# A change to a kernel

A Trainium2 kernel in raw Bass for eight cores. Each change is traced through the code before it is run; then its result is given, and at the end why.

## The inputs

From the reference program:

~~~python
kernel_name = 'mk_conv_preact_d1_conv_nchw64_92bac9'
_drawn_inputs = setup_inputs
def setup_inputs(seed: int = 0):
    np.random.seed(seed)
    _w = jnp.asarray
    def _rec_inputs():
        import jax
        import jax.numpy as jnp
        _gk = jax.random.key(seed)
        x = -0.000125 + 0.9999 * jax.random.normal(jax.random.fold_in(_gk, 1), (8, 64, 256, 256), jnp.float32)
        return x
    x = _rec_inputs()
    def _L0_conv_setup():
        import jax, jax.numpy as jnp
        import numpy as np
        P = 4
        key = jax.random.key(seed)
        k = jax.random.split(key, 6)
        B, C, H, W, HID = (8, 64, 256, 256, 256)
        return {'x': jax.random.normal(k[0], (B, C, H, W), dtype=jnp.float32), 'w1': jax.random.normal(k[1], (HID, C), dtype=jnp.float32) * 0.05, 'b1': jax.random.normal(k[2], (HID,), dtype=jnp.float32) * 0.05, 'w2': jax.random.normal(k[3], (C, HID), dtype=jnp.float32) * 0.05, 'b2': jax.random.normal(k[4], (C,), dtype=jnp.float32) * 0.05, 'cweight': jax.random.normal(k[5], (P, P // 2 + 1, C, 2), dtype=jnp.float32)}
    _L0_conv_all = _L0_conv_setup()
    _L0_conv_in = {k: v for k, v in _L0_conv_all.items() if k in ('w1', 'b1', 'w2', 'b2', 'cweight', )}
    del _L0_conv_all
    return {
        "x": x,
        "L0_conv_w1": _L0_conv_in["w1"],
        "L0_conv_b1": _L0_conv_in["b1"],
        "L0_conv_w2": _L0_conv_in["w2"],
        "L0_conv_b2": _L0_conv_in["b2"],
        "L0_conv_cweight": _L0_conv_in["cweight"],
    }
def setup_inputs(seed=0):
    import zlib
    import numpy as np
    out = dict(_drawn_inputs(seed))
    spreads = {}
    factors = {}
    for name, (base, spread) in spreads.items():
        noise = np.random.default_rng([zlib.crc32(name.encode()), seed]).standard_normal(out[name].shape)
        drawn = base * np.exp(spread * noise) if base else spread * noise
        out[name] = jnp.asarray(drawn.astype(out[name].dtype))
    for name, factor in factors.items():
        out[name] = (out[name] * factor).astype(out[name].dtype)
    return out
~~~

## The kernel

This version passes the check below.

~~~python
from contextlib import ExitStack
import numpy as np
import concourse.bass as bass
from concourse import mybir
F32 = mybir.dt.float32
F32R = mybir.dt.float32r
ALU = mybir.AluOpType
ACT = mybir.ActivationFunctionType
B, C, H, W, HID = 8, 64, 256, 256, 256
CORES = B
PATCH = 4
POS = PATCH * PATCH
EPS = 1e-5
P = 128
SETS = HID // C
NI = 2
CW = 512
CHUNKS = H // PATCH
SQ = 32
BLK = CW // SQ
CH, CL = C // SQ, SQ
QUARTERS = P // SQ
BATCHES = (32, 16)
BURSTS = [(sum(BATCHES[:b]), chunks, cl, CW // (chunks * BLK)) for b, chunks in enumerate(BATCHES)
          for cl in range(0, CL, QUARTERS * CW // (chunks * BLK))]
IN_BURSTS = len(BURSTS) * NI
SMALL = 8
N = SMALL * BLK
HALVES = 2
PART = 2 * CW // N
SMALLS = [(first, cl) for first in range(sum(BATCHES), CHUNKS, SMALL) for cl in range(0, CL, PART)]
GROUPS = IN_BURSTS + len(SMALLS)
LAST = GROUPS - 1
FIRST_LAST = LAST + 1 - CL // PART
EVERY = CHUNKS // GROUPS
RING = 4
SUMS = 8
BURST_PAIRS = range(16, 28)
STAT = 6
FREQS = PATCH * (PATCH // 2 + 1) * 2 * 2
SEL = CH * 2
PARTS = (HID, SETS * C, SETS, 1, SEL, CL, P, POS)
TRIPLE = 3
HALF_CHUNK = STAT // TRIPLE
MARKS = (32, 48, 56)
PIECES = [4] * 15 + [2, 1, 1]
LOADS = [(sum(PIECES[:n]), chunks) for n, chunks in enumerate(PIECES)]
PACED = 24
IDLE = 2
IDLE_MEAN = 3
IDLE_CENTRED = 1
STEPS = 2
TWO = 2
COUPLES = CHUNKS // TWO
AHEAD = 2
LAG = 2
Y_IN_Z = range(1, 16, 2)
KEPT = 6
IN_FLIGHT = 4
def filter_tables():
    alpha = np.zeros((CH, FREQS, NI, CH, POS, 2))
    beta = np.zeros((CH, FREQS, POS))
    r, s = np.divmod(np.arange(POS), PATCH)
    f = 0
    for u in range(PATCH):
        for v in range(PATCH // 2 + 1):
            angle = 2 * np.pi * (u * r + v * s) / PATCH
            k = (2 if v == 1 else 1) / POS
            cos, sin = np.round(np.cos(angle)), np.round(np.sin(angle))
            for one, two in ((cos, cos), (sin, sin), (-cos, sin), (sin, cos)):
                for ch in range(CH):
                    alpha[ch, f, :, ch] = k * one[None, :, None]
                    beta[ch, f] = two
                f += 1
    return alpha.reshape(CH * FREQS, P), beta.reshape(CH * FREQS, POS)
def selections():
    _, ch, _, p = np.indices((NI, CH, POS, 2)).reshape(4, P)
    return np.stack([(ch == a) & (p == b) for a in range(CH) for b in range(2)], axis=1)
def program(nc, x, xo, smalls, out):
    ctx = ExitStack()
    with ctx:
        def sb(name, shape, dt=F32):
            return ctx.enter_context(nc.sbuf_tensor(name, shape, dt))
        def ps(name, shape):
            return ctx.enter_context(nc.psum_tensor(name, shape, F32))
        def sem(name):
            return ctx.enter_context(nc.semaphore(name))
        image = sb("image", [P, CHUNKS, CW])
        hid = sb("hid", [P, KEPT, NI, CW])
        ysb = sb("ysb", [P, 2, TWO, CW])
        sums = sb("sums", [P, RING, CH, CW])
        wconv = sb("wconv", [P, CL, C])
        small = sb("small", [P, sum(PARTS)])
        w1scaled = sb("w1scaled", [P, HID])
        scaled = sb("scaled", [CH * FREQS, CL, POS])
        stats = sb("stats", [P, CHUNKS * HALF_CHUNK, TRIPLE])
        members = sb("members", [P, NI * 2, TRIPLE])
        group = sb("group", [P, 2])
        early = sb("early", [P, 2])
        nmean = sb("nmean", [P, 1])
        var = sb("var", [P, 1])
        rstd = sb("rstd", [P, 1])
        nhalf = sb("nhalf", [P, 1])
        spare = sb("spare", [P, 1])
        ends = [sum(PARTS[:n + 1]) for n in range(len(PARTS))]
        w1, w2, b1, b2, sel, cw, alpha, beta = (small[:, e - n:e] for e, n in zip(ends, PARTS))
        w2 = w2.rearrange("p (s c) -> p s c", s=SETS)
        cw, alpha, beta = (t[0:CH * FREQS] for t in (cw, alpha, beta))
        hps = ps("hps", [P, 2, NI, CW])
        yps = ps("yps", [P, TWO, CW])
        zps = ps("zps", [P, NI, CW])
        small_in = sem("small_in")
        x_in = [sem(f"x_in{n}") for n in range(IN_FLIGHT)]
        xo_in = [sem(f"xo_in{n}") for n in range(SUMS)]
        x_out = [sem(f"x_out{n}") for n in range(SUMS)]
        scaled_ready = sem("scaled_ready")
        taps_ready = sem("taps_ready")
        wconv_ready = sem("wconv_ready")
        counted = sem("counted")
        nmean_ready = sem("nmean_ready")
        var_ready = sem("var_ready")
        rstd_ready = sem("rstd_ready")
        nhalf_ready = sem("nhalf_ready")
        centred = sem("centred")
        w1_scaled = sem("w1_scaled")
        mm1_done = sem("mm1_done")
        gelu_done = sem("gelu_done")
        mm2_done = sem("mm2_done")
        ycopied = sem("ycopied")
        transposed = sem("transposed")
        z_ready = sem("z_ready")
        z_added = sem("z_added")
        def turned(c):
            return image[:, c].rearrange("p (l b) -> p b l", b=BLK)
        def channel(first, chunks, l, rows):
            return image[rows, first:first + chunks, l * BLK:(l + 1) * BLK]
        def h_of(u):
            return zps[:] if u == LAG else hps[:, (u if u < LAG else u - 1) % 2]
        def y_of(j):
            return zps[:] if j in Y_IN_Z else yps[:]
        def z_of(n):
            if n < IN_BURSTS:
                return (yps, zps)[n % NI][:]
            return (hps[:, 0], hps[:, 1], yps[:], zps[:])[n - FIRST_LAST] if n >= FIRST_LAST else zps[:]
        def sum_of(n):
            first = (n - IN_BURSTS) * EVERY
            return sums[:, n % RING] if n < IN_BURSTS else image[:, first:first + EVERY]
        block = ctx.enter_context(nc.Block())
        @block.sync
        def _(sp):
            def load(piece):
                first, chunks = LOADS[piece]
                of = slice(first, first + chunks)
                sp.dma_start(image[:, of], x[:, of]).then_inc(x_in[piece % IN_FLIGHT], 16)
            def load_sums(n):
                sp.dma_start(sum_of(n), xo[:, n]).then_inc(xo_in[n % SUMS], 16)
            for piece in range(IN_FLIGHT):
                load(piece)
            for piece in range(IN_FLIGHT, len(LOADS)):
                sp.wait_ge(x_in[piece % IN_FLIGHT], 16 * (piece // IN_FLIGHT))
                load(piece)
            for n in range(RING):
                load_sums(n)
            for n in range(LAST):
                sp.wait_ge(z_added, n + 1)
                sp.dma_start(out[:, n], sum_of(n)).then_inc(x_out[n % SUMS], 16)
                if 1 <= n <= IN_BURSTS - RING:
                    sp.wait_ge(x_out[(n - 1) % SUMS], 16 * ((n - 1) // SUMS + 1))
                    load_sums(n - 1 + RING)
                if IN_BURSTS - SUMS <= n < GROUPS - SUMS:
                    load_sums(n + SUMS)
            for ch in range(CH):
                sp.wait_ge(z_added, LAST + 1 + ch)
                sp.dma_start(out[:, LAST, ch], sum_of(LAST)[:, ch]).then_inc(x_out[LAST % SUMS], 16)
            for k in range(SUMS):
                sp.wait_ge(x_out[k], 16 * ((LAST + 1) // SUMS + (CH - 1 if k == LAST % SUMS else 0)))
        @block.gpsimd
        def _(pool):
            pool.wait_ge(small_in, 16)
            nc.gpsimd.tensor_tensor(scaled[:], cw.unsqueeze(2).broadcast_to([CH * FREQS, CL, POS]),
                                    beta.unsqueeze(1).broadcast_to([CH * FREQS, CL, POS]),
                                    ALU.mult).then_inc(scaled_ready, 1)
            pool.wait_ge(nhalf_ready, 1)
            pool.wait_ge(var_ready, 1)
            nc.gpsimd.tensor_tensor(rstd[:], var[:], nhalf[:], ALU.pow).then_inc(rstd_ready, 1)
        @block.scalar
        def _(act):
            def gelu(u):
                act.wait_ge(mm1_done, u + 1)
                nc.scalar.activation(hid[:, u % KEPT], h_of(u), ACT.Gelu,
                                     bias=b1[:, u % SETS:u % SETS + 1]).then_inc(gelu_done, 1)
            def copy_y(j):
                act.wait_ge(mm2_done, j + 1)
                if j >= 2:
                    act.wait_ge(transposed, TWO * (j - 1))
                if j < COUPLES - 1:
                    nc.scalar.activation(ysb[:, j % 2], y_of(j), ACT.Identity,
                                         bias=b2[:, 0:1]).then_inc(ycopied, TWO)
                else:
                    for a in range(TWO):
                        nc.scalar.activation(ysb[:, j % 2, a], yps[:, a], ACT.Identity,
                                             bias=b2[:, 0:1]).then_inc(ycopied, 1)
            act.dma_start(small[:], smalls).then_inc(small_in, 16)
            act.wait_ge(nhalf_ready, 1)
            nc.scalar.activation(spare[:], nhalf[:], ACT.Gelu)
            act.wait_ge(small_in, 16)
            act.wait_ge(taps_ready, 1)
            taps = zps[:, 0].rearrange("p (l o) -> p l o", o=POS)
            places = wconv[:].rearrange("p l (a o q) -> p a q l o", a=CH, o=POS)
            for n in range(SEL):
                last = nc.scalar.activation(places[:, n // 2, n % 2], taps, ACT.Copy, scale=sel[:, n:n + 1])
            last.then_inc(wconv_ready, 1)
            for u in range(LAG):
                gelu(u)
            for u in range(LAG, SETS * (BURST_PAIRS[0] + 1) + LAG):
                gelu(u)
                j, s = divmod(u - LAG, SETS)
                if s == SETS - 1:
                    copy_y(j)
            for j in BURST_PAIRS:
                for u in range(SETS * j + 6, SETS * j + 10):
                    gelu(u)
                copy_y(j + 1)
            for u in range(SETS * BURST_PAIRS[-1] + 10, COUPLES * SETS + LAG):
                if u < COUPLES * SETS:
                    gelu(u)
                j, s = divmod(u - LAG, SETS)
                if s == SETS - 1:
                    copy_y(j)
        @block.vector
        def _(dve):
            V = nc.vector
            def gather(out, first, chunks):
                behind = HALF_CHUNK * (first + chunks)
                from_ = HALF_CHUNK * first - (1 if first else 0)
                dve.drain()
                done = V.bn_aggr(out, stats[:, from_:behind].rearrange("p u s -> p (u s)"))
                if first + chunks == CHUNKS:
                    done.then_inc(counted, 1)
                dve.drain()
            def condense(first, mark):
                gather(early[:], first, mark - first)
                triple = stats[:, HALF_CHUNK * mark - 1]
                V.memset(triple[:, 0:1], mark * CW)
                V.tensor_copy(triple[:, 1:2], early[:, 0:1])
                V.tensor_scalar(triple[:, 2:3], early[:, 1:2], mark * CW, None, ALU.mult)
            def moments():
                gather(members[:, 0, 1:], MARKS[-1], CHUNKS - MARKS[-1])
                V.tensor_copy(members[0:C, 1], members[C:P, 0])
                V.tensor_copy(members[C:P, 1], members[0:C, 0])
                dve.drain()
                V.stream_shuffle(members[:, NI:], members[:, 0:NI],
                                 [m ^ 1 for m in range(32)]).then_inc(counted, 1)
                dve.drain()
                V.bn_aggr(group[:], members[:].rearrange("p u s -> p (u s)"))
                dve.drain()
                V.tensor_scalar(var[:], group[:, 1:2], EPS, None, ALU.add).then_inc(var_ready, 1)
                V.tensor_scalar(nmean[:], group[:, 0:1], -1.0, None, ALU.mult).then_inc(nmean_ready, 1)
            def centre(j):
                for c in range(TWO * j, TWO * j + TWO):
                    V.tensor_scalar(image[:, c], image[:, c], nmean[:], None, ALU.add).then_inc(centred, 1)
            def transpose(j, a):
                dve.wait_ge(ycopied, TWO * j + a + 1)
                V.transpose(turned(TWO * j + a), ysb[:, j % 2, a]).then_inc(transposed, 1)
            def add_x(n):
                dve.wait_ge(z_ready, n // NI + 1 if n < IN_BURSTS else n + 1 - IN_BURSTS // NI)
                dve.wait_ge(xo_in[n % SUMS], 16 * (n // SUMS + 1))
                part = sum_of(n)
                if n < LAST:
                    V.tensor_tensor(part, z_of(n), part, ALU.add).then_inc(z_added, 1)
                else:
                    for i in range(NI):
                        V.tensor_tensor(part[:, i], z_of(n)[:, i], part[:, i], ALU.add).then_inc(z_added, 1)
            V.memset(nhalf[:], -0.5).then_inc(nhalf_ready, 1)
            V.memset(members[:, :, 0:1], 1.0)
            for piece, (first, chunks) in enumerate(LOADS):
                if first in MARKS:
                    condense(max((0, *(m for m in MARKS if m < first))), first)
                dve.wait_ge(x_in[piece % IN_FLIGHT], 16 * (piece // IN_FLIGHT + 1))
                for c in range(first, first + chunks):
                    done = V.bn_stats(stats[:, HALF_CHUNK * c:HALF_CHUNK * (c + 1)], image[:, c])
                    if c >= CHUNKS - PACED:
                        done.then_inc(counted, 1)
            moments()
            dve.wait_ge(nmean_ready, 1)
            centre(0)
            dve.wait_ge(rstd_ready, 1)
            V.tensor_scalar(w1scaled[:, 0:C], w1[:, 0:C], rstd[:], None, ALU.mult).then_inc(w1_scaled, 1)
            V.tensor_scalar(w1scaled[:, C:], w1[:, C:], rstd[:], None, ALU.mult).then_inc(w1_scaled, 1)
            for j in range(1, AHEAD):
                centre(j)
            for j in range(COUPLES):
                n = IN_BURSTS + j - BURST_PAIRS[-1] - 2
                if IN_BURSTS <= n:
                    add_x(n)
                if j + AHEAD < COUPLES:
                    centre(j + AHEAD)
                transpose(j, 0)
                if j in BURST_PAIRS:
                    k = BURST_PAIRS.index(j)
                    add_x(NI * k)
                    add_x(NI * k + 1)
                transpose(j, 1)
            for n in range(FIRST_LAST - 1, GROUPS):
                add_x(n)
        @block.tensor
        def _(pe):
            T = nc.tensor
            def tiles():
                for i in range(NI):
                    for a in range(TWO):
                        h = i if a == 0 else 1 - i
                        yield a, i, h, slice(i * C, (i + 1) * C), slice(h * C, (h + 1) * C)
            def mm1(u):
                j, s = divmod(u, SETS)
                if s == 0:
                    pe.wait_ge(centred, TWO * (j + 1))
                if u < 2:
                    pe.wait_ge(w1_scaled, u + 1)
                if u > LAG:
                    pe.wait_ge(gelu_done, u - (2 if u <= 2 * LAG else 1))
                h = h_of(u)
                for a, i, _, own, there in tiles():
                    last = T.matmul(h[there, i], w1scaled[own, s * C:(s + 1) * C], image[own, TWO * j + a],
                                    start=True, stop=True)
                last.then_inc(mm1_done, 1)
            def mm2(u):
                j, s = divmod(u, SETS)
                pe.wait_ge(gelu_done, u + 1)
                if j > 1 and s == 0:
                    pe.wait_ge(ycopied, TWO * (j if j > Y_IN_Z[-1] + 1 else j - 1))
                if j - 1 in BURST_PAIRS and s == 0:
                    pe.wait_ge(z_added, NI * BURST_PAIRS.index(j - 1) + 1)
                y = y_of(j)
                for a, i, h, own, there in tiles():
                    last = T.matmul(y[own, h], w2[there, s], hid[there, u % KEPT, i],
                                    start=s == 0, stop=s == SETS - 1)
                if s == SETS - 1:
                    last.then_inc(mm2_done, 1)
            def convolve_burst(k, j):
                first, chunks, cl, fours = BURSTS[k]
                n = chunks * BLK
                pe.wait_ge(transposed, first + chunks)
                pe.wait_ge(ycopied, TWO * (j + 1))
                if k:
                    pe.wait_ge(z_added, NI * k)
                for m in range(fours):
                    for q in range(QUARTERS):
                        l = cl + m * QUARTERS + q
                        for row in range(QUARTERS):
                            i, ch = divmod(row, CH)
                            rows = slice(row * SQ, (row + 1) * SQ)
                            last = T.matmul(z_of(NI * k + i)[q * SQ:(q + 1) * SQ, ch, m * n:(m + 1) * n],
                                            wconv[rows, l, ch * SQ:(ch + 1) * SQ],
                                            channel(first, chunks, l, rows), start=True, stop=True)
                last.then_inc(z_ready, 1)
            def convolve(n):
                first, cl = SMALLS[n - IN_BURSTS]
                pe.wait_ge(transposed, first + SMALL)
                if n < FIRST_LAST:
                    pe.wait_ge(z_added, n)
                if n == LAST:
                    pe.wait_ge(z_added, FIRST_LAST)
                for j in range(PART):
                    m, h = divmod(j, HALVES)
                    for i in range(NI):
                        rows = slice(i * C, (i + 1) * C)
                        last = T.matmul(z_of(n)[h * C:(h + 1) * C, i, m * N:(m + 1) * N], wconv[rows, cl + j],
                                        channel(first, SMALL, cl + j, rows), start=True, stop=True)
                last.then_inc(z_ready, 1)
            pe.wait_ge(small_in, 16)
            pe.wait_ge(scaled_ready, 1)
            T.matmul(zps[:, 0], alpha, scaled[:].rearrange("p l o -> p (l o)"),
                     start=True, stop=True).then_inc(taps_ready, 1)
            def idle(products):
                for _ in range(products):
                    T.matmul(hps[:, 0, 0, 0:P], wconv[:, 0:2].rearrange("p l c -> p (l c)"),
                             wconv[:, 2:4].rearrange("p l c -> p (l c)"), start=True, stop=True)
            pe.wait_ge(wconv_ready, 1)
            for c in range(PACED):
                pe.wait_ge(counted, c + 1)
                idle(IDLE)
            for step in range(STEPS):
                pe.wait_ge(counted, PACED + step + 1)
                idle(IDLE)
            pe.wait_ge(nmean_ready, 1)
            idle(IDLE_MEAN)
            for c in range(TWO):
                pe.wait_ge(centred, c + 1)
                idle(IDLE_CENTRED)
            for u in range(LAG):
                mm1(u)
            for u in range(LAG, SETS * (BURST_PAIRS[0] + 1) + LAG):
                mm1(u)
                mm2(u - LAG)
            for j in BURST_PAIRS:
                first = SETS * j + 6
                mm1(first)
                mm1(first + 1)
                convolve_burst(BURST_PAIRS.index(j), j)
                mm1(first + 2)
                mm1(first + 3)
                for v in range(SETS * (j + 1), SETS * (j + 2)):
                    mm2(v)
            n = IN_BURSTS
            convolve(n)
            for u in range(SETS * BURST_PAIRS[-1] + 10, COUPLES * SETS + LAG):
                if u < COUPLES * SETS:
                    mm1(u)
                mm2(u - LAG)
                if (u - LAG) % SETS == SETS - 1:
                    n += 1
                    convolve(n)
            pe.wait_ge(ycopied, CHUNKS)
            for n in range(FIRST_LAST, GROUPS):
                convolve(n)
def kernel(x, L0_conv_w1, L0_conv_b1, L0_conv_w2, L0_conv_b2, L0_conv_cweight):
    import concourse.bacc as bacc
    from concourse.bass_utils import run_bass_kernel_spmd
    w1t = np.asarray(L0_conv_w1).T
    alphas, betas = filter_tables()
    by_freq = np.asarray(L0_conv_cweight).reshape(PATCH, PATCH // 2 + 1, CH, CL, 2).transpose(2, 0, 1, 4, 3)
    small = [
        np.concatenate([w1t] * NI),
        np.concatenate([np.asarray(L0_conv_w2).T.reshape(SETS, C, C).transpose(1, 0, 2).reshape(C, SETS * C)] * NI),
        np.concatenate([np.asarray(L0_conv_b1).reshape(SETS, C).T] * NI),
        np.concatenate([np.asarray(L0_conv_b2)] * NI)[:, None],
        selections(),
        np.repeat(by_freq.reshape(CH * FREQS // 2, CL), 2, axis=0),
        alphas,
        betas,
    ]
    smalls = np.zeros((P, sum(PARTS)), np.float32)
    for n, a in enumerate(small):
        smalls[:len(a), sum(PARTS[:n]):sum(PARTS[:n + 1])] = a
    tiled = np.asarray(x).reshape(B, CH, CL, CHUNKS, PATCH, NI, BLK, 2, PATCH)
    placed = tiled.transpose(0, 5, 1, 2, 3, 6, 4, 8, 7).reshape(B, P, CHUNKS, CW)
    crossed = tiled.copy()
    crossed[:, :, :, :, :, 1] = tiled[:, :, :, np.arange(CHUNKS) ^ 1][:, :, :, :, :, 1]
    onto = np.empty((B, P, GROUPS, CH, CW), np.float32)
    for k, (first, chunks, cl, fours) in enumerate(BURSTS):
        part = crossed[:, :, cl:cl + QUARTERS * fours, first:first + chunks]
        part = part.reshape(B, CH, fours, QUARTERS, chunks, PATCH, NI, BLK, 2, PATCH)
        onto[:, :, NI * k:NI * (k + 1)] = part.transpose(0, 3, 5, 9, 8, 6, 1, 2, 4, 7).reshape(B, P, NI, CH, CW)
    for n, (first, cl) in enumerate(SMALLS, IN_BURSTS):
        part = crossed[:, :, cl:cl + PART, first:first + SMALL]
        part = part.reshape(B, CH, PART // HALVES, HALVES, SMALL, PATCH, NI, BLK, 2, PATCH)
        onto[:, :, n] = part.transpose(0, 3, 1, 5, 9, 8, 6, 2, 4, 7).reshape(B, P, NI, CW)
    maps = [{"x": np.ascontiguousarray(placed[b]), "xo": np.ascontiguousarray(onto[b]), "smalls": smalls} for b in range(B)]
    nc = bacc.Bacc("TRN2", target_bir_lowering=False, num_devices=CORES)
    args = [nc.dram_tensor(name, a.shape, mybir.dt.from_np(a.dtype), kind="ExternalInput").ap()
            for name, a in maps[0].items()]
    out = nc.dram_tensor("out", (P, GROUPS, CH, CW), F32, kind="ExternalOutput").ap()
    program(nc, *args, out)
    result = run_bass_kernel_spmd(nc, maps, core_ids=list(range(CORES)))
    sums = np.stack([core["out"] for core in result.results])
    crossed = np.empty_like(tiled)
    for k, (first, chunks, cl, fours) in enumerate(BURSTS):
        part = sums[:, :, NI * k:NI * (k + 1)].reshape(B, QUARTERS, PATCH, PATCH, 2, NI, CH, fours, chunks, BLK)
        crossed[:, :, cl:cl + QUARTERS * fours, first:first + chunks] = part.transpose(
            0, 6, 7, 1, 8, 2, 5, 9, 4, 3).reshape(B, CH, QUARTERS * fours, chunks, PATCH, NI, BLK, 2, PATCH)
    for n, (first, cl) in enumerate(SMALLS, IN_BURSTS):
        part = sums[:, :, n].reshape(B, HALVES, CH, PATCH, PATCH, 2, NI, PART // HALVES, SMALL, BLK)
        crossed[:, :, cl:cl + PART, first:first + SMALL] = part.transpose(
            0, 2, 7, 1, 8, 3, 6, 9, 5, 4).reshape(B, CH, PART, SMALL, PATCH, NI, BLK, 2, PATCH)
    result = crossed.copy()
    result[:, :, :, :, :, 1] = crossed[:, :, :, np.arange(CHUNKS) ^ 1][:, :, :, :, :, 1]
    return result.reshape(B, C, H, W)
~~~

## The check

Each version is built for the chip and then run in the instruction-level simulator with its race detector on. The run must end, and the outputs must be finite and agree with the reference within bounds. A version can fail by a data race, a semaphore race, a deadlock, NaN or inf, wrong values, a read of memory that it has not written, or a refusal by the build. The simulator fills memory that was never written with NaN and refuses most reads of bytes that still belong to an earlier tile.

## Change 1, to the kernel above

~~~diff
--- before.py
+++ after.py
@@ -161,19 +161,12 @@
                 load(piece)
             for n in range(RING):
                 load_sums(n)
-            for n in range(LAST):
-                sp.wait_ge(z_added, n + 1)
-                sp.dma_start(out[:, n], sum_of(n)).then_inc(x_out[n % SUMS], 16)
-                if 1 <= n <= IN_BURSTS - RING:
-                    sp.wait_ge(x_out[(n - 1) % SUMS], 16 * ((n - 1) // SUMS + 1))
-                    load_sums(n - 1 + RING)
-                if IN_BURSTS - SUMS <= n < GROUPS - SUMS:
+            for n in range(IN_BURSTS):
+                sp.wait_ge(x_out[n % SUMS], 16 * (n // SUMS + 1))
+                if n < IN_BURSTS - RING:
+                    load_sums(n + RING)
+                if n >= IN_BURSTS - SUMS:
                     load_sums(n + SUMS)
-            for ch in range(CH):
-                sp.wait_ge(z_added, LAST + 1 + ch)
-                sp.dma_start(out[:, LAST, ch], sum_of(LAST)[:, ch]).then_inc(x_out[LAST % SUMS], 16)
-            for k in range(SUMS):
-                sp.wait_ge(x_out[k], 16 * ((LAST + 1) // SUMS + (CH - 1 if k == LAST % SUMS else 0)))
         @block.gpsimd
         def _(pool):
             pool.wait_ge(small_in, 16)
@@ -183,6 +176,14 @@
             pool.wait_ge(nhalf_ready, 1)
             pool.wait_ge(var_ready, 1)
             nc.gpsimd.tensor_tensor(rstd[:], var[:], nhalf[:], ALU.pow).then_inc(rstd_ready, 1)
+            for n in range(LAST):
+                pool.wait_ge(z_added, n + 1)
+                pool.dma_start(out[:, n], sum_of(n)).then_inc(x_out[n % SUMS], 16)
+            for ch in range(CH):
+                pool.wait_ge(z_added, LAST + 1 + ch)
+                pool.dma_start(out[:, LAST, ch], sum_of(LAST)[:, ch]).then_inc(x_out[LAST % SUMS], 16)
+            for k in range(SUMS):
+                pool.wait_ge(x_out[k], 16 * ((LAST + 1) // SUMS + (CH - 1 if k == LAST % SUMS else 0)))
         @block.scalar
         def _(act):
             def gelu(u):
~~~

### Trace

1. The diff, hunk by hunk.
   - SP hunk: the store loop over `range(LAST)`, the two `CH` stores and the closing `x_out` waits leave SP. A loop over `range(IN_BURSTS)` remains; it waits on `x_out[n % SUMS]` and calls `load_sums(n + RING)` and `load_sums(n + SUMS)`. Buffers touched: `sums` and the first chunks of `image`. Semaphores: `x_out`, `xo_in`.
   - Pool hunk: after the `ALU.pow` instruction come the 31 stores, the two half stores of the last group and the final waits, all issued from `pool`. Semaphores: `z_added`, `x_out`.

2. Constants. The batch of 32 chunks gives `fours` 1 and a step of 4, so 8 bursts. The batch of 16 gives `fours` 2 and a step of 8, so 4 bursts. `IN_BURSTS` = 24. `SMALLS` has 2 × 4 = 8 entries, so `GROUPS` = 32, `LAST` = 31, `FIRST_LAST` = 28, `EVERY` = 2. Groups 0 to 23 use `sums[:, n % 4]`; groups 24 to 31 use `image` chunks 2(n−24) and the next, that is chunks 0 to 15.

3. Is every load still issued exactly once? The old ring condition `1 <= n <= 20` loaded n+3, that is 4 to 23. The new condition `n < IN_BURSTS - RING` is n = 0..19 and loads n+4, again 4 to 23. The old `16 <= n < 24` loaded 24 to 31; the new `n >= 16` inside a 24-trip loop loads the same. Groups 0 to 3 come from the untouched loop before. The set is unchanged.

4. Slot reuse in `sums`. Trip 0: SP waits `x_out[0] >= 16`, then loads group 4 into slot 0. That 16 comes from store 0, so its read of slot 0 has completed. Trip 10: `x_out[2] >= 32` covers stores 2 and 10; group 14 goes into slot 2, which store 10 read. Trip 19: `x_out[3] >= 48` covers stores 3, 11 and 19; group 23 goes into slot 3. The DVE write of that slot precedes the store through `pool.wait_ge(z_added, n + 1)`, so both hazards are covered.

5. Removed waits: SP no longer waits on `z_added` at all. Does the load into `image` still follow the readers there? Trip 16 loads group 24 into chunks 0 and 1, after `x_out[0] >= 48`. The third 16 comes from store 16, which Pool issues after `z_added >= 17`. `add_x(16)` waited `z_ready >= 9`, the increment of burst 8's last matmul. The Trainium skill's TensorE page states that matmuls start and complete in program order, so bursts 0 to 7, the readers of chunks 0 to 31, have finished. Earlier mm1 reads of those chunks precede them on the same queue, and the transposes into them were awaited by `pe.wait_ge(transposed, first + chunks)`. The order now runs through a store's completion and is later than before. Trip 23 loads group 31 into chunks 14 and 15 behind the same chain.

6. Can `x_out` be met by a mixture of two stores in flight? Pool issues stores without waiting for earlier ones, so this is a real question: the skill's DMA page warns that two DMAs sharing one semaphore can fill a count early. `x_out[0]` serves stores 0, 8, 16, 24. Store 8 needs `z_added >= 9`, hence `add_x(8)`, which waits on `xo_in[0] >= 32`, hence load 8. SP issues load 8 in trip 4, after its trip 0 wait `x_out[0] >= 16`. Store 8 therefore cannot start before store 0 completes and SP's wait passes. In general, for n up to 15, load n+8 belongs to trip n+4. For n = 16 to 23 load n+8 belongs to trip n itself, after its wait. Store 31's two halves likewise follow load 31 in trip 23, after `x_out[7] >= 48`.

7. The two half stores do share `x_out[7]` in flight, but the only wait on that stretch is for the full total. Stores 7, 15, 23 and two halves give 5 × 16 = 80; the wait computes 16 × (32 // 8 + 1) = 80. For k = 0 to 6 there are four stores and a wait of 64. All outputs have landed when Pool ends.

8. `xo_in` sharing. Load n+8 increments the semaphore that `add_x(n)` waits on. For n+8 ≤ 23 it is issued after store n+4 completed, so `z_added` had reached n+5 and DVE's wait for n was passed. For 24 to 31 it is issued after store n completed, with the same result. No two loads of one residue are in flight together.

9. Deadlock. Pool's stores stand behind `small_in`, `nhalf_ready` and `var_ready`, all produced without any store. `add_x(0..3)` needs only the four early loads. Thereafter load n+4 needs store n, which needs `add_x(n)`, an earlier add. Load 24 needs store 16, and load 31 needs store 23; DVE reaches `add_x(24)` only after adds 0 to 23, so nothing points forward. SP reaches trip 16 having issued loads up to 19, so add 16 is fed; trip 16 issues load 20 before load 24. PE waits on `z_added` exactly as before. No cycle appears.

10. Legality on Pool. The stores move fp32 from SBUF to DRAM, with no cast and no transpose and no PSUM operand, so the software queue permits them. Each covers 128 partitions with one 4 KiB run (2 KiB for the halves), few descriptors. Its descriptor rings use the 16 KiB carveout; the tensors add up to about 195,900 bytes of about 212,800, so the carveout is clear. `sum_of`, `out`, `x_out` and `z_added` are all names of `program`. Port locking against DVE, which the skill's SBUF page describes, delays descriptors but does not reorder data.

11. Weighing. No compute or address changed, and the stores carry the same data. The riskiest new access is the load of later groups into `image` and `sums` by SP, whose only guard is now Pool's store completion. It is closed by `sp.wait_ge(x_out[n % SUMS], 16 * (n // SUMS + 1))` together with `pool.wait_ge(z_added, n + 1)`. The residual risk is shared counting on `x_out`, closed by the load chain of step 6. The forecast is a pass.

Verdict before the run: it passes the check (chance of passing: 92 in 100).

### Result

The version passed the check. It also gave the right result on a Trainium2 chip.

## Why change 1 passed

A near version failed with a data race:

~~~text
RaceCondition: Single-core race (core 0)
READ(image) without proper synchronization with prior op WRITE(image) that updates xo_in0 to 64, but this READ only waited on xo_in0 >= 32. The prior op is SDMA packets on HWDGE queue of SP (qSPDynamicHW) engines 0,1,2,3,4,5,6,7,8,9,10,11,12,13,14,15 (#35 on engine 0).
Prior Instruction I-114 :  SP DMACopy out=[dt.float32@image_set:[[32768, 128], [1, 1024]]] in=[dt.float32@xo_set+24576:[[32768, 128], [1, 1024]]] queue=qSPDynamicHW mode=Copy oob_is_err=True cce_op=AluOpType.bypass single_packet=False ant_dge_precooked=True  update:S[xo_in0]+=16
[cut]
~~~

From that version to this one:

~~~diff
--- before.py
+++ after.py
@@ -162,9 +162,10 @@
             for n in range(RING):
                 load_sums(n)
-            for n in range(IN_BURSTS - RING):
+            for n in range(IN_BURSTS):
                 sp.wait_ge(x_out[n % SUMS], 16 * (n // SUMS + 1))
-                load_sums(n + RING)
-                if n + RING >= IN_BURSTS - SUMS:
-                    load_sums(n + RING + SUMS)
+                if n < IN_BURSTS - RING:
+                    load_sums(n + RING)
+                if n >= IN_BURSTS - SUMS:
+                    load_sums(n + SUMS)
         @block.gpsimd
         def _(pool):
~~~

The easiest place to break it is the reload of `image`. Groups 24 to 31 land in chunks 0 to 15, and bursts 0 to 7 read chunks 0 to 31 of the same tensor. With SP's `z_added` wait gone, the only guard is `sp.wait_ge(x_out[n % SUMS], 16 * (n // SUMS + 1))` ahead of `if n >= IN_BURSTS - SUMS`.

In trip 16 that wait needs store 16, hence `z_added` 17, hence `add_x(16)`, whose `z_ready` wait is 9. TensorE matmuls complete in program order (skill page), so burst 7 has finished reading before load 24 is issued.

The near version issued `load_sums(n + RING + SUMS)` from trip 12: load 24 came after store 12. `add_x(12)` waits only for `z_ready` 7, so burst 7 was still unordered. The message fits: the write's source starts at `xo_set+24576`, which is 24 × 1024, group 24, and it raises `xo_in0` to 64. The reader's own line is cut, but the code leaves only burst 7: bursts 0 to 6 end before store 12, later matmuls read other chunks, and burst 7's `z_added` wait of 14 carries `add_x(8)`'s `xo_in0 >= 32` and no higher count. Load 25, after store 13, had the same gap by the code; the message does not name it.

The later trip also keeps load 24 from sharing `xo_in0` in flight with load 16. The near version issued both in trip 12; no message names that.

The trace in hindsight. Step 5 decided it: it followed load 24 through store 16 and `z_ready` 9 to the end of burst 8, which covers burst 7. Steps 6 and 8 close the counting on `x_out` and `xo_in` by the trip in which each load is issued. Recounted and correct: 24 burst groups, 32 groups, final waits of 64 and 80, and about 195,900 bytes. The result bears out the moved Pool stores and the absence of a deadlock, in the simulator and in the chip run.

To carry over. When stores move to another queue and reloads are left to wait on store completions, check for each reload which store it waits for, and that this store comes after the last matmul reading the reloaded bytes. Check also that the previous load on the same semaphore is no longer in flight where a wait counts it alone.
